# A change to a kernel

A Trainium2 kernel in raw Bass. Each change is traced through the code before it is run; then its result is given, and at the end why.

## The inputs

From the reference program:

~~~python
kernel_name = 'mk_decoder_postln_d2_seqx_r4_8d17c4'
~~~

The reference program's inputs, by name, type and shape:

~~~text
x: float32 [8, 256, 256]
ctx_768: float32 [8, 256, 192]
mask_BxS_bf1: bool [8, 256]
mask_BxS2_bf1: bool [8, 256]
L0_attn_in_proj_w: float32 [1024, 256]
L0_attn_conv_w: float32 [512, 1, 4]
L0_attn_conv_b: float32 [512]
L0_attn_x_proj_w: float32 [33, 512]
L0_attn_dt_proj_w: float32 [512, 1]
L0_attn_dt_proj_b: float32 [512]
L0_attn_A_log: float32 [512, 16]
L0_attn_D: float32 [512]
L0_attn_out_proj_w: float32 [256, 512]
L0_xattn_Wq: float32 [256, 512]
L0_xattn_Wk: float32 [192, 512]
L0_xattn_Wv: float32 [192, 512]
L0_xattn_Wo: float32 [512, 256]
L0_xattn_bo: float32 [256]
L0_ffn_gate_w: float32 [16, 256]
L0_ffn_w1: float32 [16, 256, 1024]
L0_ffn_w2: float32 [16, 1024, 256]
L1_attn_ln1_scale: float32 [256]
L1_attn_ln1_bias: float32 [256]
L1_attn_wq: float32 [256, 16, 16]
L1_attn_wk: float32 [256, 16, 16]
L1_attn_wv: float32 [256, 16, 16]
L1_attn_wo: float32 [16, 16, 256]
L1_attn_ln2_scale: float32 [256]
L1_attn_ln2_bias: float32 [256]
L1_attn_w1: float32 [256, 1024]
L1_attn_b1: float32 [1024]
L1_attn_w2: float32 [1024, 256]
L1_attn_b2: float32 [256]
L1_xattn_Wq: float32 [256, 128]
L1_xattn_Wk: float32 [192, 128]
L1_xattn_Wv: float32 [192, 256]
L1_xattn_W_film_in: float32 [256, 512]
L1_xattn_b_film_in: float32 [512]
L1_xattn_W_film_out: float32 [256, 512]
L1_xattn_b_film_out: float32 [512]
L1_xattn_g_norm_in: float32 [256]
L1_xattn_b_norm_in: float32 [256]
L1_xattn_g_norm_out: float32 [256]
L1_xattn_b_norm_out: float32 [256]
L1_xattn_g_ffn: float32 [256]
L1_xattn_b_ffn: float32 [256]
L1_xattn_W1: float32 [256, 1024]
L1_xattn_b1: float32 [1024]
L1_xattn_W2: float32 [1024, 256]
L1_xattn_b2: float32 [256]
L1_xattn_log_dt: float32 [256]
L1_xattn_A_re: float32 [256, 64]
L1_xattn_A_im: float32 [256, 64]
L1_xattn_C_re: float32 [256, 64]
L1_xattn_C_im: float32 [256, 64]
L1_xattn_D_skip: float32 [256]
L1_xattn_mod_gate: float32 []
L1_ffn_w_q: float32 [256, 2048]
L1_ffn_bn_gamma: float32 [2048]
L1_ffn_bn_beta: float32 [2048]
L1_ffn_keys: float32 [8, 64, 2, 128]
L1_ffn_down_embed: float32 [4096, 256]
L1_ffn_up_embed: float32 [4096, 256]
~~~

## The kernel

This version passes the check below. Parts that the changes do not touch are left out, as marked.

~~~python
from contextlib import ExitStack, contextmanager
import numpy as np
import concourse.bass as bass
from concourse import mybir
P = 128
B, S, D = 8, 256, 256
T = B * S
NT = T // P
KD = D // P
G4 = 512
F32 = mybir.dt.float32
BF16 = mybir.dt.bfloat16
# ... lines 13 to 21 left out
        self.eng, self.sem, self.n, self.base = eng, sem, 0, 0
    def link(self, ins):
        self.n += 1
        ins.then_inc(self.sem, 1)
        self.eng.wait_ge(self.sem, self.base + self.n)
# ... lines 27 to 40 left out
class Stage:
# ... lines 42 to 49 left out
    def sb(self, name, shape, dt=F32):
        return self.ctx.enter_context(self.nc.sbuf_tensor(f"{self.name}_{name}", shape, dt))
    def ps(self, name, shape, dt=F32):
        return self.ctx.enter_context(self.nc.psum_tensor(f"{self.name}_{name}", shape, dt))
    def sem(self, name):
        self.semaphores.append(self.nc.alloc_semaphore(f"{self.name}_{name}"))
        return self.semaphores[-1]
    def block(self):
        return self.nc.Block(f"{self.name}_block")
class Loads:
# ... lines 60 to 67 left out
    def wait(self, eng):
        eng.wait_ge(self.loaded, 16 * len(self.pairs))
class Inputs:
    def __init__(self, nc, name):
        self.nc, self.name, self.buffers, self.pairs = nc, name, ExitStack(), []
    def sb(self, name, shape, dt=F32):
        return self.buffers.enter_context(self.nc.sbuf_tensor(f"{self.name}_{name}", shape, dt, side="right"))
    def ready(self):
        self.loads = Loads(self.nc, f"{self.name}_inputs", self.pairs)
# ... lines 77 to 84 left out
def stage_load(nc, io, X, XT, ident, with_x):
    loads = [(XT[:], io["xT"].rearrange("(k p) t -> p k t", p=P)), (ident[:], io["ident"])]
    loads = Loads(nc, "first", loads + ([load_tokens(io, X)] if with_x else []))
# ... lines 88 to 104 left out
def products(nc, name, jobs, loads, dve_only=False, ahead=(), beside=None, evictor_needs=(), follow=None, joined=()):
# ... lines 106 to 178 left out
def finish_norm(nc, name, X, XT, ident, residual, total=None, base=None, out=None, also=None, eps=EPS5,
# ... lines 180 to 183 left out
    RB, LAG = 4, 3
    with Stage(nc, name) as st:
        R = st.ps("R", [P, RB, 512])
        TP = st.ps("TP", [P, 2, 512])
# ... lines 188 to 272 left out
        self.x, self.out, self.ident = x, out, ident
# ... lines 274 to 283 left out
        ch = Chain(v, self.chain)
# ... lines 285 to 302 left out
def norm_only(nc, name, x, out, XT, ident, base=None, eps=EPS5, scale=None, bias=None, loads=None, ahead=(),
              store=None):
    with Stage(nc, name) as st:
        TP = st.ps("TP", [P, 4, 512])
# ... lines 307 to 319 left out
        with st.block() as block:
# ... lines 321 to 376 left out
            def _(act):
                if loads:
                    loads.wait(act)
                for g in range(NT // GT + 1):
# ... lines 381 to 384 left out
                    if g and XT is not None:
                        for t in range((g - 1) * GT, g * GT):
                            act.wait_ge(turned, t + 1)
                            tok = slice(t * P, (t + 1) * P)
                            if scale is None:
                                act.activation(XT[:, :, tok], TP[:, t % 4, 0:D].rearrange("p (k n) -> p k n", k=KD),
                                               ACT.Copy).then_inc(turned_read, 1)
# ... lines 392 to 396 left out
DI, DS, DC = 512, 16, 4
NBC = 2 * DS + 1
NCH = DI // P
# ... lines 400 to 405 left out
def stage_mamba(nc, io, X, XT, ident, KF, inputs):
    with ExitStack() as outer:
        U = outer.enter_context(nc.sbuf_tensor("mamba_U", [P, NPASS, HALF], F32))
        WO = outer.enter_context(nc.sbuf_tensor("mamba_WO", [P, NCH, D], F32))
        with Stage(nc, "mamba") as st:
# ... lines 411 to 413 left out
            CW = st.sb("CW", [P, NCH, DC])
# ... lines 415 to 419 left out
            with Stage(nc, "mamba_in") as s2:
# ... lines 421 to 446 left out
                with s2.block() as block:
                    @block.sync
                    def _(sp):
# ... lines 450 to 453 left out
                        sp.dma_start(CW[:], io["L0_attn_conv_w"].rearrange("(k p) o n -> p k (o n)", p=P)).then_inc(loaded, 16)
# ... lines 455 to 462 left out
                        x_load.wait(sp)
# ... lines 464 to 525 left out
                    def _(v):
# ... lines 527 to 540 left out
                        for g in range(NG):
                            for c in range(NCH):
# ... lines 543 to 550 left out
                                v.sem_inc(u_read, 1)
# ... lines 552 to 560 left out
            with Stage(nc, "scan") as s3:
# ... lines 562 to 572 left out
                YL = s3.sb("YL", [P, 2, DI])
# ... lines 574 to 576 left out
                TP = s3.ps("TP", [P, SLOTS, DI])
# ... lines 578 to 613 left out
                with s3.block() as block:
                    @block.sync
                    def _(sp):
                        sp.wait_ge(rows_written, 16 * NG)
                        for r in range(NROW):
# ... lines 619 to 621 left out
                            sp.dma_start(BS[:, r % ROWS, :], brows[s:s + 1, g * G4:(g + 1) * G4].to_broadcast([P, G4])).then_inc(b_loaded[r % ROWS], 16)
# ... lines 623 to 680 left out
                    def _(act):
# ... lines 682 to 696 left out
                        def keep(g, tb):
# ... lines 698 to 700 left out
                            act.activation(YS[:, tb, :], YT[:, tb, :], ACT.Copy).then_inc(y_copied, 1)
                        act.wait_ge(c_turned, 1)
                        act.activation(CT[:], TP[:, 0, :].rearrange("p (t s) -> p t s", s=2 * DS)[:, :, DS:], ACT.Copy).then_inc(c_copied, 1)
# ... lines 704 to 790 left out
def stage_xattn(nc, io, X, XT, ident, KF, inputs):
    with Stage(nc, "xa") as st:
# ... lines 793 to 795 left out
        with Stage(nc, "xb") as s1:
            KT = s1.sb("KT", [P, NIN, T])
            V = s1.sb("V", [P, NT, INNER])
            CT, WQ, WK, WV = inputs.CT, inputs.WQ, inputs.WK, inputs.WV
# ... lines 800 to 824 left out
def attention(nc, ident, QT, KT, V, X, BO, out_loads):
    NU = B * NIN
    SCALE = float(DH) ** -0.5
    with Stage(nc, "attn") as st:
# ... lines 829 to 833 left out
        SC = st.ps("SC", [P, 2, 4, S])
        TP = st.ps("TP", [P, 2, 2, S])
# ... lines 836 to 847 left out
        with st.block() as block:
# ... lines 849 to 889 left out
            def _(act):
# ... lines 891 to 898 left out
                def out_copy(m):
                    act.wait_ge(out_ready, m + 1)
                    b, c = m // NIN, m % NIN
                    act.activation(QT[:, c, b * S:(b + 1) * S], OT[:, m % 2, 0:S], ACT.Copy).then_inc(out_copied, 1)
                exps(0)
                for m in range(NU):
# ... lines 905 to 909 left out
                    act.activation(PT[:, m % 2, 0], TP[:, 0], ACT.Copy).then_inc(turned_act, 1)
# ... lines 911 to 914 left out
            def _(pool):
                HALVES = NU // NT
                out_loads.wait(pool)
                for m in range(NU):
# ... lines 919 to 923 left out
                    part = slice(m % HALVES * (D // HALVES), (m % HALVES + 1) * (D // HALVES))
# ... lines 925 to 951 left out
HC_ = CAP // 2
# ... lines 953 to 955 left out
NF = 2 * 2
# ... lines 957 to 961 left out
class ContextProducts:
    RING = 4
    def __init__(self, nc, st, io, tables):
        self.io = io
# ... lines 966 to 972 left out
        self.loads = Loads(nc, "context", load_context(io, self.CT) + load_split(self.WK, io["L1_xattn_Wk"]) + load_split(self.WV, io["L1_xattn_Wv"]))
# ... lines 974 to 977 left out
    def tensor(self, pe):
        self.loads.wait(pe)
# ... lines 980 to 1002 left out
class S4dTables:
    def __init__(self, keep, st, io):
        self.io = io
# ... lines 1006 to 1058 left out
    def exponents(self, v):
        ch = self.small = Chain(v, self.small_chain)
# ... lines 1061 to 1072 left out
        v.tensor_tensor(W[:, 1:4, :], W[:, 1:4, :], W[:, 4:7, :], ALU.subtract).then_inc(self.exponents_ready, 1)
# ... lines 1074 to 1079 left out
        ch = self.small
# ... lines 1081 to 1102 left out
    def gpsimd_program(self, pool):
        ch = Chain(pool, self.pool_chain)
        def wide(x):
            return x.rearrange("p (d o) -> p d o", o=1).to_broadcast([P, D, LO])
        for n, x in enumerate((self.UU, self.U2, self.VV)):
# ... lines 1108 to 1110 left out
            pool.tensor_tensor(x[:], x[:], self.TT[:], ALU.subtract).then_inc(self.fraction_ready, 1)
# ... lines 1112 to 1141 left out
def moe_route(nc, io, X, XT, ident, TO, FROM, WT, dispatch, first_loads, tables):
    with Stage(nc, "route") as st:
# ... lines 1144 to 1179 left out
        with st.block() as block:
# ... lines 1181 to 1216 left out
            def _(v):
# ... lines 1218 to 1241 left out
                v.sem_inc(onehot_ready, 1)
# ... lines 1243 to 1272 left out
def moe_experts(nc, io, ident, dispatch, answers, kernel, tables, context, W1, W2, first_loads):
# ... lines 1274 to 1279 left out
    with Stage(nc, "experts") as st:
# ... lines 1281 to 1286 left out
        TP = st.ps("TP", [P, 512])
        HP = st.ps("HP", [P, 4, 512])
        YT = st.ps("YT", [P, 512])
        YP = st.ps("YP", [HC_, 2, D])
# ... lines 1291 to 1302 left out
        y_ready = st.sem("y_ready")
# ... lines 1304 to 1306 left out
        with st.block() as block:
            @block.sync
            def _(sp):
# ... lines 1310 to 1312 left out
                for e in range(NE):
                    if e >= 2:
                        sp.wait_ge(y_ready, e - 1)
# ... lines 1316 to 1337 left out
            def _(pe):
# ... lines 1339 to 1366 left out
                for e in range(NE):
                    if e >= 2:
                        pe.wait_ge(w_loaded[e % 2], 32 * (e // 2))
                    else:
                        first_loads.wait(pe)
# ... lines 1372 to 1396 left out
                    ins.then_inc(y_ready, 1)
# ... lines 1398 to 1401 left out
            def _(act):
                for e in range(NE):
                    for q in (0, 2):
                        act.wait_ge(hid_ready, 4 * e + q + 1)
                        if e >= 2:
                            act.wait_ge(y_ready, e - 1)
                        out, hid = relu_out(e, q)
                        act.activation(out, hid, ACT.Relu).then_inc(relu_act, 1)
                    act.wait_ge(y_ready, e + 1)
                    if e >= 2:
                        act.wait_ge(y_turned, e - 1)
                    act.activation(YS[:, e % 2].rearrange("p k n -> p (k n)"), YT[:, 0:KD * CAP], ACT.Copy).then_inc(ys_copied, 1)
                    tables.scalar_step(act, e + 1)
            @block.vector
            def _(v):
# ... lines 1417 to 1421 left out
                def answers_out(e):
# ... lines 1423 to 1425 left out
                    v.tensor_copy(YE[:, e % 2], YP[:]).then_inc(y_copied, 1)
# ... lines 1427 to 1430 left out
                for e in range(NE):
                    for q in (1, 3):
                        v.wait_ge(hid_ready, 4 * e + q + 1)
                        if e >= 2:
                            v.wait_ge(y_ready, e - 1)
# ... lines 1436 to 1450 left out
LHC = LH // LC
# ... lines 1452 to 1456 left out
def mlp(nc, name, XT, W1, B1, HT, func, loads, base, B2, ahead):
    with Stage(nc, name) as st:
# ... lines 1459 to 1462 left out
        with st.block() as block:
            @block.tensor
            def _(pe):
                loads.wait(pe)
# ... lines 1467 to 1477 left out
            def _(pool):
                loads.wait(pool)
                add_row(pool, base, B2)
            @block.scalar
            def _(act):
                loads.wait(act)
# ... lines 1484 to 1494 left out
        self.X = X
# ... lines 1496 to 1505 left out
def combine_norms(nc, name, late, X1, XT, ident, GA, ones, rest, scale, bias, loads, ahead):
    GROUPS = (slice(0, 2), slice(2, 6), slice(6, 10), slice(10, 14), slice(14, 16))
    NG = len(GROUPS)
    X, MV, RS, NB = late.X, late.MV, late.RS, late.NB
    with Stage(nc, name) as st:
        TP = st.ps("TP", [P, 4, 512])
# ... lines 1512 to 1524 left out
        with st.block() as block:
# ... lines 1526 to 1539 left out
            def _(v):
                ch = Chain(v, dve_chain)
                for g in range(NG + 1):
# ... lines 1543 to 1555 left out
                    if g:
# ... lines 1557 to 1560 left out
                        for t in tiles(g - 1):
                            v.tensor_scalar(X1[:, t, :], X[:, t, :], MV[:, t, 0:1], RS[:, 1, t:t + 1], ALU.subtract, ALU.mult).then_inc(normed, 1)
# ... lines 1563 to 1573 left out
            def _(act):
                loads.wait(act)
# ... lines 1576 to 1586 left out
def stage_performer(nc, io, X, XT, ident, KF, inputs):
    with Stage(nc, "pf") as st:
        LN = st.sb("LN", [P, 4, KD])
# ... lines 1590 to 1595 left out
        mlp_loads = Loads(nc, "pfmlp", [(W1[:], io["L1_attn_w1"].rearrange("(k p) n -> p k n", p=P)), (B1[:], io["L1_attn_b1"]),
                                        (W2[:], io["L1_attn_w2"].rearrange("(k p) n -> p k n", p=P)), (B2[:], io["L1_attn_b2"])])
        with Stage(nc, "pg") as s1:
# ... lines 1599 to 1602 left out
            WQ = s1.sb("WQ", [P, KD, LQ * P])
# ... lines 1604 to 1609 left out
            loads = Loads(nc, "pfproj", [(WQ[:], io["L1_attn_wq"].rearrange("(k p) n -> p k n", p=P)),
# ... lines 1611 to 1617 left out
            combine_norms(nc, "pfln1", late, X1, XT, ident, GA, VA[:].rearrange("p t h d -> p (t h) d")[:, :, LD:2 * LD], inputs, scale=LN[:, 0, :], bias=LN[:, 1, :],
                          loads=Loads(nc, "pfln1", [(LN[:], io["L1_attn_ln"])]), ahead=[loads])
# ... lines 1620 to 1657 left out
def turn_tiles(nc, name, Y, YT, ident):
    with Stage(nc, name) as st:
        TP = st.ps("TP", [P, 4, 512])
        turned = st.sem("turned")
        read = st.sem("read")
        with st.block() as block:
# ... lines 1664 to 1672 left out
            def _(act):
                for t in range(NT):
                    act.wait_ge(turned, t + 1)
                    act.activation(YT[:, :, t * P:(t + 1) * P], TP[:, t % 4, 0:D].rearrange("p (k n) -> p k n", k=KD), ACT.Copy).then_inc(read, 1)
def performer_core(nc, ident, QT, KT, VA, MASK, AO):
    NU = B * LC
    HALF = LHC // 2
    with Stage(nc, "pfcore") as st:
# ... lines 1681 to 1683 left out
        SC = st.ps("SC", [P, LHC, 512])
        OP = st.ps("OP", [P, 2, 512])
        TP = st.ps("TP", [P, 2, 512])
# ... lines 1687 to 1695 left out
        with st.block() as block:
# ... lines 1697 to 1738 left out
            def _(act):
                def rest(m):
# ... lines 1741 to 1743 left out
                    act.activation(A[:, m % 2, HALF:LHC].rearrange("p h a q -> p h (a q)"), SC[:, HALF:LHC, 0:3 * P], ACT.Copy).then_inc(rest_copied, 1)
                def out_copy(m):
# ... lines 1746 to 1748 left out
                    act.activation(OS[:, m % 2, :], OP[:, m % 2, 0:S], ACT.Copy).then_inc(out_copied, 1)
# ... lines 1750 to 1762 left out
            def _(v):
                ch = Chain(v, dve_chain)
                def norm(m):
                    b, c = m // LC, m % LC
                    v.wait_ge(turned, m + 1)
                    tp = TP[:, m % 2, 0:S].rearrange("p (a h d) -> p a h d", a=2, h=LHC)
# ... lines 1769 to 1773 left out
                    v.tensor_tensor(heads[:, :, :, c % PAR, :],
                                    tp[:, :, :, 0:LD], RD[:].rearrange("p a (h o) -> p a h o", o=1).to_broadcast([P, 2, LHC, LD]),
                                    ALU.mult).then_inc(normed, 1)
                for m in range(NU):
# ... lines 1778 to 1780 left out
                    v.tensor_tensor(A[:, m % 2, 0:HALF].rearrange("p h a q -> p h (a q)"), SC[:, 0:HALF, 0:3 * P],
                                    MASK[:].rearrange("p (o a) q -> p o (a q)", o=1).to_broadcast([P, HALF, 3 * P]), ALU.mult).then_inc(masked, 1)
                    if m >= 3:
                        norm(m - 3)
                for m in range(NU - 3, NU):
                    norm(m)
# ... lines 1787 to 1798 stand in the diff
        B2 = st.sb("B2", [P, D])
        LN = st.sb("LN", [P, 2, KD])
        GB = st.sb("GB", [P, 2, D])
        mlp_loads = Loads(nc, "s4mlp", [(LN[:], io["L1_xattn_ffn_ln"]), (W1, io["L1_xattn_W1"].rearrange("(k p) n -> p k n", p=P)),
                                        (B1[:], io["L1_xattn_b1"]), (W2, io["L1_xattn_W2"].rearrange("(k p) n -> p k n", p=P)),
                                        (B2[:], io["L1_xattn_b2"]), (GB[:], io["L1_xattn_norm_out"])])
        with Stage(nc, "s4c") as s0:
# ... lines 1806 to 1814 stand in the diff
            mlp(nc, "s4mlp", XT, W1, B1, HT, ACT.Gelu, mlp_loads, Z, B2, next_inputs.loads)
            finish_gram(nc, "s4end", X, Z, XT, ident, FO, next_inputs.GS, mlp_product(HT, W2), GB, mlp_loads)
    return next_inputs
def topk_inputs(nc, io):
# ... lines 1819 to 1822 left out
    x.M8 = x.sb("M8", [P, T], U8)
    x.TM8 = x.sb("TM8", [P, NT], U8)
# ... lines 1825 to 1832 stand in the diff
        WI = st.sb("WI", [P, 2, KD, 2 * D])
        BI = st.sb("BI", [1, 2, 2 * D])
# ... lines 1835 to 1837 left out
        for n, name in enumerate(("in", "out")):
            film_pairs += [(WI[:, n], io["L1_xattn_W_film_" + name].rearrange("(k p) n -> p k n", p=P)),
                           (BI[:, n, :], io["L1_xattn_b_film_" + name])]
        film_loads = Loads(nc, "film", film_pairs)
        WQ, KT, V, M8, TM8 = inputs.WQ, inputs.KT, inputs.V, inputs.M8, inputs.TM8
# ... lines 1843 to 1846 left out
        SS = st.sb("SS", [P, RB, XH, S])
        WW = st.sb("WW", [P, 2, XH, S])
        DG = st.sb("DG", [P, XH, P])
        AT = st.sb("AT", [P, 2, 2, P])
        MX = st.sb("MX", [P, 2, XH, TOPK])
        MJ = st.sb("MJ", [P, XH, TOPK])
# ... lines 1853 to 1858 stand in the diff
        queries_ready = st.sem("queries_ready")
        queries_read = st.sem("queries_read")
# ... lines 1861 to 1865 left out
        scores_read = st.sem("scores_read")
# ... lines 1867 to 1879 left out
        pooled_read = st.sem("pooled_read")
        film_ready = st.sem("film_ready")
# ... lines 1882 to 1889 stand in the diff
                film_loads.issue(sp)
                conv_loads.issue(sp)
            @block.tensor
            def _(pe):
                def queries(g):
                    if g >= 2:
                        pe.wait_ge(queries_read, g - 1)
# ... lines 1897 to 1906 stand in the diff
                        ins = pe.matmul(SC[:, h, 0:S], QT[r, n * P:(n + 1) * P], KT[r, b * S:(b + 1) * S], start=True, stop=True,
                                        tile_position=(h * XD, 0))
                    ins.then_inc(scores_ready, 1)
                def turn(n):
                    pe.wait_ge(probs_ready, n + 1)
                    pe.wait_ge(scale_ready, n + 1)
                    if n >= 2:
                        pe.wait_ge(pooled_read, n - 1)
                    for k in range(2):
                        for h in range(XH):
                            ins = pe.matmul(TP[:, n % 2, 0, k * P:(k + 1) * P], SS[:, n % RB, h, k * P:(k + 1) * P], DG[:, h, :],
# ... lines 1918 to 1926 left out
                def film(n, i):
                    pe.wait_ge(pooled_read, n + 1)
                    if n == 0:
                        pe.wait_ge(queries_read, T // G4)
# ... lines 1931 to 1937 stand in the diff
                scores(0)
                queries(1)
# ... lines 1940 to 1942 left out
                film_loads.wait(pe)
                for n in range(NT + 1):
# ... lines 1945 to 1949 left out
                        turn(n - 1)
                    if 2 <= n < NT:
# ... lines 1952 to 1957 stand in the diff
            def _(pool):
                ch = Chain(pool, pool_chain)
                inputs.loads.wait(pool)
                def mask(n):
                    b = n // 2
                    if n % 2 == 0:
                        ch.link(pool.tensor_scalar(MB[:, b % 2], M8[:, b * S:(b + 1) * S], -MASKED, MASKED, ALU.mult, ALU.add))
                    pool.wait_ge(scores_read, n + 1)
                    pool.tensor_tensor(SS[:, n % RB], SS[:, n % RB], MB[:, b % 2].rearrange("p (o q) -> p o q", o=1).to_broadcast([P, XH, S]),
                                       ALU.add).then_inc(masked, 1)
                def selected(n):
                    pool.wait_ge(exps_ready, n + 1)
                    pool.tensor_tensor(SS[:, n % RB], SS[:, n % RB], WW[:, n % 2], ALU.subtract).then_inc(probs_ready, 1)
                def film(n):
                    pool.wait_ge(applied, n + 1)
                    ch.link(pool.tensor_tensor(Z[:, n, :], Z[:, n, :], GB[:, 0, :], ALU.mult))
                    ch.link(pool.tensor_tensor(Z[:, n, :], Z[:, n, :], GB[:, 1, :], ALU.add))
# ... lines 1975 to 1980 stand in the diff
                for n in range(NT + 2):
                    if 1 <= n <= NT:
                        selected(n - 1)
                    if n >= 2:
# ... lines 1985 to 1990 stand in the diff
                    act.wait_ge(queries_ready, g + 1)
                    act.activation(QT[:, g * G4:(g + 1) * G4], FP[:, g % 2, :], ACT.Copy).then_inc(queries_read, 1)
                def scale(n):
                    act.wait_ge(scores_ready, n + 1)
                    if n >= RB:
                        act.wait_ge(turned, n - RB + 1)
                    act.activation(SS[:, n % RB], SC[:, :, 0:S], ACT.Copy, scale=float(XD) ** -0.5).then_inc(scores_read, 1)
                def exp_all(n):
                    act.wait_ge(first_struck, n + 1)
                    act.activation(NM[:, n % 2, :], MX[:, n % 2, :, 0], ACT.Copy, scale=-1.0).then_inc(shift_ready, 1)
                    act.wait_ge(shift_ready, n + 1)
                    for h in range(XH):
                        act.activation(SS[:, n % RB, h, :], SS[:, n % RB, h, :], ACT.Exp, bias=NM[:, n % 2, h:h + 1])
# ... lines 2004 to 2013 left out
                def diagonal(n):
# ... lines 2015 to 2017 left out
                    for h in range(XH):
                        ins = act.activation(DG[:, h, :], ident[:, 0:P], ACT.Copy, scale=SM[:, n % 2, h:h + 1])
                    ins.then_inc(scale_ready, 1)
                def apply(n):
                    if n == 0:
                        act.wait_ge(norm_ready, 1)
                    act.activation(Z[:, n, :], X[:, n, :], ACT.Identity, scale=RS[:, n:n + 1], bias=NB[:, n:n + 1]).then_inc(applied, 1)
                def film(n):
                    act.wait_ge(film_ready, 2 * n + 1)
                    if n >= 2:
                        act.wait_ge(updated, n - 1)
                    act.activation(FI[:, n % 2, 0:D], FP[:, 0, 0:D], ACT.Identity, scale=GATE[:], bias=ident[:, ONES:ONES + 1])
                    act.activation(FI[:, n % 2, D:2 * D], FP[:, 0, D:2 * D], ACT.Copy, scale=GATE[:]).then_inc(film_in_read, 1)
                def film_out(n):
                    act.wait_ge(film_ready, 2 * n + 2)
                    act.activation(FO[:, n, :], FP[:, 1, :], ACT.Copy, scale=GATE[:]).then_inc(film_out_read, 1)
                def turned_out(n):
                    act.wait_ge(turned, n + 1)
# ... lines 2036 to 2042 stand in the diff
                act.wait_ge(stats_ready, 1)
                act.activation(RS[:], MV[:, :, 1], ACT.Sqrt, bias=ident[:, EPS5:EPS5 + 1]).then_inc(std_ready, 1)
# ... lines 2045 to 2047 left out
                film_loads.wait(act)
                for n in range(NT + 2):
# ... lines 2050 to 2061 left out
                    if n < NT:
                        sums(n)
                    if n >= 2:
# ... lines 2065 to 2070 stand in the diff
                def norm_stats():
                    for t in range(NT):
                        ins = v.bn_stats(raw[:, t, :], X[:, t, :])
# ... lines 2074 to 2082 left out
                def inverse(n):
                    v.wait_ge(sums_ready, n + 1)
                    ch.link(v.reciprocal(SM[:, n % 2, :], SM[:, n % 2, :]))
                    v.scalar_tensor_tensor(SM[:, n % 2, :], SM[:, n % 2, :], 1.0 / XH, TM8[:, n:n + 1].to_broadcast([P, XH]),
                                           ALU.mult, ALU.mult).then_inc(inverse_ready, 1)
                inputs.loads.wait(v)
# ... lines 2089 to 2091 left out
                for n in range(NT):
# ... lines 2093 to 2097 left out
                    for r in range(LAST + 1):
# ... lines 2099 to 2115 left out
                        for i, pair in enumerate(PAIRS):
# ... lines 2117 to 2124 left out
                            elif r == 0 and i:
                                ins.then_inc(first_struck, 1)
                            else:
# ... lines 2128 to 2145 stand in the diff
        shift_ready = st.sem("shift_ready")
        y_ready = st.sem("y_ready")
        y_read = st.sem("y_read")
# ... lines 2149 to 2152 left out
        turned_read = st.sem("turned_read")
        dve_chain = st.sem("dve_chain")
        pool_chain = st.sem("pool_chain")
# ... lines 2156 to 2161 stand in the diff
            def _(sp):
# ... lines 2163 to 2184 stand in the diff
                        j, t = 2 * m + a, tile_of(m, a)
                        pe.wait_ge(normed, j + 1)
                        if j >= 2:
                            pe.wait_ge(turned_read, j - 1)
# ... lines 2189 to 2199 stand in the diff
                turn(2 * NP - 2)
                turn(2 * NP - 1)
            @block.gpsimd
            def _(pool):
                ch = Chain(pool, pool_chain)
# ... lines 2205 to 2225 stand in the diff
                def std(m):
                    act.wait_ge(stats_ready, m + 1)
                    act.activation(RS[:, m], MV[:, m, :, 1], ACT.Sqrt, bias=ident[:, EPS5:EPS5 + 1]).then_inc(std_ready, 1)
                def turned_out(m):
                    for a in range(2):
                        j, t = 2 * m + a, tile_of(m, a)
                        act.wait_ge(turned, j + 1)
                        for k in range(KD):
                            ins = act.activation(XT[:, k, t * P:(t + 1) * P], TP[:, j % 2, k * P:(k + 1) * P], ACT.Identity,
                                                 scale=LN[:, 0, k:k + 1], bias=LN[:, 1, k:k + 1])
                        ins.then_inc(turned_read, 1)
                for pr in range(NP):
# ... lines 2238 to 2241 left out
                    std(2 * pr + 1)
                turned_out(2 * NP - 2)
                turned_out(2 * NP - 1)
# ... lines 2245 to 2258 stand in the diff
                    pr, h = divmod(m, 2)
                    v.wait_ge(y_ready, m + 1)
                    z = tiles(Z, pr)[:, :, h, :]
                    fo = tiles(FO, pr)[:, :, h, :]
                    v.scalar_tensor_tensor(z, fo[:, :, 0:D], 1.0, YP[:, h], ALU.add, ALU.mult).then_inc(y_read, 1)
# ... lines 2264 to 2266 left out
                    for a in range(2):
                        ins = v.bn_stats(raw[:, m, a, :], Z[:, tile_of(m, a), :])
# ... lines 2269 to 2272 left out
                def apply(m):
                    v.wait_ge(stats_ready, m + 1)
                    v.wait_ge(std_ready, m + 1)
                    ch.link(v.reciprocal(RS[:, m], RS[:, m]))
                    for a in range(2):
# ... lines 2278 to 2292 stand in the diff
HK = PH * PK
J2 = NK // 2
GW_ = D + 2
# ... lines 2296 to 2300 left out
def stage_peer(nc, io, X, XT, ident, KF, inputs):
    with Stage(nc, "pe") as st:
# ... lines 2303 to 2307 left out
        peer_sides(nc, XT, ident, SV, IV, expert_loads, inputs)
        inputs.free()
# ... lines 2310 to 2321 left out
def finish_gram(nc, name, X, Z, XT, ident, XC, GS, residual, affine, needs):
    LATE = 4
    with Stage(nc, name) as st:
        R = st.ps("R", [P, 2, 512])
        TP = st.ps("TP", [P, 2, 512])
# ... lines 2327 to 2351 left out
        with st.block() as block:
            @block.tensor
            def _(pe):
# ... lines 2355 to 2373 left out
                needs.wait(pe)
# ... lines 2375 to 2385 left out
            def _(v):
                ch = Chain(v, dve_chain)
                def total(t):
                    v.wait_ge(residual_ready, t + 1)
                    v.tensor_tensor(Z[:, t, :], R[:, t % 2, 0:D], Z[:, t, :], ALU.add).then_inc(residual_read, 1)
# ... lines 2391 to 2393 left out
                def norm(t):
# ... lines 2395 to 2397 left out
                    v.tensor_scalar(Z[:, t, :], Z[:, t, :], MV[:, 0, t, 0:1], RS[:, 0, t:t + 1], ALU.subtract, ALU.mult).then_inc(normed, 1)
# ... lines 2399 to 2403 left out
                def norm2(t):
# ... lines 2405 to 2407 left out
                    v.tensor_scalar(X[:, t, :], X[:, t, :], MV[:, 1, t, 0:1], RS[:, 1, t:t + 1], ALU.subtract, ALU.mult).then_inc(normed2, 1)
# ... lines 2409 to 2418 left out
            def _(pool):
                ch = Chain(pool, pool_chain)
                needs.wait(pool)
                pool.memset(XC[:, :, D:GW_], 1.0).then_inc(ones_ready, 1)
                for t in range(NT + 4):
                    if t < NT:
                        pool.wait_ge(normed, t + 1)
                        ch.link(pool.tensor_tensor(Z[:, t, :], Z[:, t, :], affine[:, 0, :], ALU.mult))
                        pool.tensor_tensor(Z[:, t, :], Z[:, t, :], affine[:, 1, :], ALU.add).then_inc(affine_done, 1)
                    u = t - 4
                    if u >= 0:
# ... lines 2430 to 2432 left out
                        pool.tensor_tensor(XC[:, u, 0:D], X[:, u, :], ROW[:], ALU.subtract).then_inc(centered, 1)
            @block.scalar
            def _(act):
                for t in range(NT + 4):
# ... lines 2437 to 2443 left out
                    if u >= 0:
                        act.wait_ge(turned, u + 1)
                        act.activation(XT[:, :, u * P:(u + 1) * P], TP[:, u % 2, 0:D].rearrange("p (k n) -> p k n", k=KD),
                                       ACT.Copy).then_inc(turned_read, 1)
                        if u == 0:
                            act.wait_ge(row_ready, 1)
                            act.activation(ROW[:], RP[:, 0:D], ACT.Copy, scale=1.0 / P).then_inc(row_copied, 1)
# ... lines 2451 to 2454 left out
def peer_sides(nc, XT, ident, SV, IV, expert_loads, inputs):
# ... lines 2456 to 2462 left out
    with Stage(nc, "sides") as st:
        WQ, WQT, KEYS, BN, SPLIT, GS = inputs.WQ, inputs.WQT, inputs.KEYS, inputs.BN, inputs.SPLIT, inputs.GS
# ... lines 2465 to 2483 left out
        TP = st.ps("TP", [P, KD, CK])
# ... lines 2485 to 2509 left out
        with st.block() as block:
# ... lines 2511 to 2514 left out
            def _(pe):
# ... lines 2516 to 2557 left out
                inputs.loads.wait(pe)
# ... lines 2559 to 2573 left out
            def _(act):
# ... lines 2575 to 2577 left out
                def copies(g):
# ... lines 2579 to 2582 left out
                    act.activation(BH[0:3, 0, :], BP[0:3, 0:CK], ACT.Copy).then_inc(bias_copied, 1)
                    act.wait_ge(folded, g + 1)
                    act.activation(WT_[:, g % 2], WTP[:], ACT.Copy).then_inc(folded_copied, 1)
                    act.wait_ge(rest_ready, g + 1)
                    act.activation(BH[0:3, 1, :], BX[0:3, :], ACT.Copy).then_inc(rest_copied, 1)
                    act.wait_ge(turned, g + 1)
                    act.activation(WP[:, :, g * CK:(g + 1) * CK], TP[:], ACT.Copy).then_inc(turned_copied, 1)
# ... lines 2590 to 2593 left out
            def _(v):
# ... lines 2595 to 2608 left out
                def scales(g):
# ... lines 2610 to 2614 left out
                    v.tensor_tensor(SHIFT[:, cs(g)], BN[:, 1, cs(g)], MEAN[:, cs(g)], ALU.subtract).then_inc(affine_ready, 1)
# ... lines 2616 to 2634 left out
                inputs.loads.wait(v)
# ... lines 2636 to 2656 left out
            def _(pool):
                def scale_keys(g):
                    pool.wait_ge(affine_ready, 2 * g + 2)
                    pool.tensor_copy(T3[:, cs(g), :], SHIFT[:, cs(g)].rearrange("p (c o) -> p c o", o=1).to_broadcast([P, CG, 3])).then_inc(shift_ready, 1)
# ... lines 2661 to 2668 left out
                inputs.loads.wait(pool)
# ... lines 2670 to 2676 left out
def peer_experts(nc, io, X, XT, ident, SV, IV, DOWN, UP, expert_loads):
# ... lines 2678 to 2680 left out
    NP = J2 // 2
# ... lines 2682 to 2692 left out
    with Stage(nc, "ex") as st:
# ... lines 2694 to 2728 left out
        with st.block() as block:
# ... lines 2730 to 2734 left out
            def _(pe):
# ... lines 2736 to 2770 left out
                expert_loads.wait(pe)
# ... lines 2772 to 2789 left out
            def _(act):
                for b in range(NB):
                    for q in range(NP):
# ... lines 2793 to 2800 left out
                        if q == TURN_AT * PU + PU - 1:
                            n = turn_place(b, 0)
                            act.wait_ge(hidden, n + 1)
                            act.activation(KEYS[:, b % 2, 0:2, :], HP[:, n % 2], ACT.Copy).then_inc(hidden_read, 1)
                            act.wait_ge(hidden, n + 2)
                            act.activation(KEYS[:, b % 2, 2, :], HP[:, (n + 1) % 2, 0, :], ACT.Copy).then_inc(hidden_read, 1)
# ... lines 2807 to 2824 left out
            def _(v):
# ... lines 2826 to 2843 left out
                def pick(b, a):
# ... lines 2845 to 2852 left out
                    if a == TB - 1:
                        v.tensor_tensor(PR[:], TV[:], TV[:, :, 0:1].to_broadcast([P, N, PK]), ALU.subtract).then_inc(picked, 1)
# ... lines 2855 to 2876 left out
                def probabilities(b):
# ... lines 2878 to 2885 left out
                    v.tensor_tensor(DUP[:, 2, :, 1, :], pr, h16, ALU.subtract).then_inc(arranged, 1)
# ... lines 2887 to 2914 left out
FIRST_INPUTS = {stage_xattn: xattn_inputs, stage_s4d: topk_inputs, stage_peer: sides_inputs}
# ... lines 2916 to 2921 left out
def build(nc, io, out, stages=None):
    io = dict(io)
    io["topk_keys"] = nc.dram_tensor("topk_keys", (P, T), F32).ap()
    io["topk_values"] = nc.dram_tensor("topk_values", (P, NT, D), F32).ap()
    with nc.sbuf_tensor("X", [P, NT, D], F32) as X, nc.sbuf_tensor("XT", [P, KD, T], F32) as XT, \
            nc.sbuf_tensor("ident", [P, NI], F32) as ident, ExitStack() as until_peer:
        KF = until_peer.enter_context(nc.sbuf_tensor("KF", [P, NF, D], F32))
# ... lines 2929 to 2932 left out
        inputs = None
        for stage in stages:
            if stage is stage_peer:
                until_peer.close()
            if inputs is None and stage in FIRST_INPUTS:
                inputs = FIRST_INPUTS[stage](nc, io)
                issue_inputs(nc, inputs)
            inputs = stage(nc, io, X, XT, ident, KF, inputs)
# ... lines 2941 to 2951 left out
def layouts(inputs):
    a = {k: np.asarray(v) for k, v in inputs.items()}
    io = {}
# ... lines 2955 to 3003 left out
    forward = np.stack([np.cos(angle).reshape(S, 2, P), -np.sin(angle).reshape(S, 2, P)], axis=2).reshape(S, NF, P)
# ... lines 3005 to 3023 left out
    io = {name: nc.dram_tensor(f"in_{name}", a.shape, mybir.dt.from_np(a.dtype), kind="ExternalInput").ap()
          for name, a in arrays.items()}
# ... lines 3026 to 3029 left out
~~~

## The check

Each version is built for the chip and then run in the instruction-level simulator with its race detector on. The run must end, and the outputs must be finite and agree with the reference within bounds. A version can fail by a data race, a semaphore race, a deadlock, NaN or inf, wrong values, a read of memory that it has not written, or a refusal by the build. The simulator fills memory that was never written with NaN and refuses most reads of bytes that still belong to an earlier tile.

## Change 1, to the kernel above

~~~diff
--- before.py
+++ after.py
@@ -1787,12 +1787,14 @@
 XH, XD = 4, 32
 TOPK = 32
 MASKED, TAKEN = -3e38, -3.4e38
+CTR = 4
 def stage_s4d(nc, io, X, XT, ident, KF, inputs):
     with Stage(nc, "s4") as st:
         Z = st.sb("Z", [P, NT, D])
         FO = st.sb("FO", [P, NT, 2 * D])
         CW = st.sb("CW", [P, 2 * KD * HID])
-        CTT = CW[:].rearrange("p (k t) -> p k t", k=KD)
+        CTT = CW[:, 0:CTR * KD * P].rearrange("p (k t) -> p k t", k=KD)
+        XS = CW[:, CTR * KD * P:].rearrange("p (b q d) -> p b q d", q=NF, d=D)
         W1 = CW[:, 0:KD * HID].rearrange("p (k n) -> p k n", k=KD)
         W2 = CW[:, KD * HID:2 * KD * HID].rearrange("p (c d) -> p c d", c=NHID)
         B1 = st.sb("B1", [P, 1, NHID])
@@ -1806,9 +1808,12 @@
             DFT = s0.sb("DFT", [P, 2, NF, P])
             INV = s0.sb("INV", [P, NF, 2, P])
             SK = s0.sb("SK", [P, D])
+            YF2 = s0.sb("YF", [P, NF // 2, 2, 2, D])
+            pairs_in_XT = XT[:].rearrange("p f (r c b d) -> p r f c b d", r=2, c=2, b=2)
+            YF = [pairs_in_XT[:, 0], pairs_in_XT[:, 1], YF2[:]]
             conv_loads = Loads(nc, "cv", [(DFT[:], io["dft"]), (INV[:], io["dft_inverse"]), (SK[:], io["L1_xattn_D_skip"])])
-            topk_attention(nc, io, X, XT, ident, CTT, Z, FO, conv_loads, inputs)
-            s4d_convolve(nc, DFT, INV, SK, KF, X, Z, FO, XT, ident, LN, conv_loads, mlp_loads)
+            topk_attention(nc, io, X, XT, ident, CTT, XS, Z, FO, DFT, SK, KF, YF, conv_loads, inputs)
+            s4d_convolve(nc, DFT, INV, KF, YF, X, Z, FO, XT, ident, LN, mlp_loads)
         with Stage(nc, "s6") as s1:
             HT = s1.sb("HT", [P, NHID, T])
             next_inputs = sides_inputs(nc, io)
@@ -1825,8 +1830,9 @@
     x.pairs = [(x.WQ[:], io["L1_xattn_Wq"].rearrange("(k p) n -> p k n", p=P)), (x.KT[:], io["topk_keys"]), (x.V[:], io["topk_values"]),
                (x.M8[:], io["vision_mask"]), (x.TM8[:], io["text_mask"])]
     return x.ready()
-def topk_attention(nc, io, X, XT, ident, CTT, Z, FO, conv_loads, inputs):
-    RB = 3
+def topk_attention(nc, io, X, XT, ident, CTT, XS, Z, FO, DFT, SK, KF, YF, conv_loads, inputs):
+    RB, XB = 3, 3
+    DFT_LAG, PROD_LAG, SKIP_AT = 3, 5, 2
     with Stage(nc, "tk") as st:
         QT = st.sb("QT", [P, T])
         MB = st.sb("MB", [P, 2, S])
@@ -1853,6 +1859,7 @@
         NM = st.sb("NM", [P, 2, XH])
         SM = st.sb("SM", [P, 2, XH])
         FI = st.sb("FI", [P, 2, 2 * D])
+        PA = st.sb("PA", [P, 2, NF // 2, D])
         SC = st.ps("SC", [P, XH, 512])
         TP = st.ps("TP", [P, 2, 2, D])
         FP = st.ps("FP", [P, 2, 2 * D])
@@ -1882,8 +1889,13 @@
         film_in_read = st.sem("film_in_read")
         film_out_read = st.sem("film_out_read")
         updated = st.sem("updated")
+        spectrum_ready = st.sem("spectrum_ready")
+        spectrum_read = st.sem("spectrum_read")
+        multiplied = st.sem("multiplied")
         pool_chain = st.sem("pool_chain")
         dve_chain = st.sem("dve_chain")
+        def half_at(n, lag):
+            return n - lag if 0 <= n - lag < 2 * (B - 2) else None
         with st.block() as block:
             @block.sync
             def _(sp):
@@ -1897,10 +1909,22 @@
                     for k in range(KD):
                         ins = pe.matmul(FP[:, g % 2, :], WQ[:, k, :], XT[:, k, g * G4:(g + 1) * G4], start=(k == 0), stop=(k == KD - 1))
                     ins.then_inc(queries_ready, 1)
+                def transform(i):
+                    b, ft = divmod(i, 2)
+                    if i == 0:
+                        conv_loads.wait(pe)
+                    pe.wait_ge(updated, 2 * b + 2)
+                    pe.wait_ge(scores_read, min(NT, i + DFT_LAG + 3))
+                    for q in (2 * ft, 2 * ft + 1):
+                        for h in range(2):
+                            ins = pe.matmul(SC[:, q, S:S + D], DFT[:, h, q, :], Z[:, 2 * b + h, :], start=(h == 0), stop=(h == 1))
+                    ins.then_inc(spectrum_ready, 1)
                 def scores(n):
                     pe.wait_ge(queries_read, n // 4 + 1)
                     if n:
                         pe.wait_ge(scores_read, n)
+                    if half_at(n - 3, DFT_LAG) is not None:
+                        pe.wait_ge(spectrum_read, half_at(n - 3, DFT_LAG) + 1)
                     b = n // 2
                     for h in range(XH):
                         r = slice(h * XD, (h + 1) * XD)
@@ -1931,7 +1955,7 @@
                     else:
                         pe.wait_ge(film_out_read if i else film_in_read, n)
                     for k in range(KD):
-                        pe.matmul(FP[:, i, :], CTT[:, k, n * P:(n + 1) * P], WI[:, i, k, :], start=(k == 0), stop=False)
+                        pe.matmul(FP[:, i, :], CTT[:, k, n % CTR * P:(n % CTR + 1) * P], WI[:, i, k, :], start=(k == 0), stop=False)
                     add_bias(pe, ident, FP[:, i, :], BI[:, i, :]).then_inc(film_ready, 1)
                 inputs.loads.wait(pe)
                 queries(0)
@@ -1952,6 +1976,8 @@
                         film(n - 2, 1)
                     if n:
                         pool_context(n - 1)
+                        if half_at(n, DFT_LAG) is not None:
+                            transform(half_at(n, DFT_LAG))
                         film(n - 1, 0)
                 film(NT - 1, 1)
             @block.gpsimd
@@ -1975,6 +2001,21 @@
                     pool.wait_ge(film_in_read, n + 1)
                     ch.link(pool.tensor_tensor(Z[:, n, :], Z[:, n, :], FI[:, n % 2, 0:D], ALU.mult))
                     pool.tensor_tensor(Z[:, n, :], Z[:, n, :], FI[:, n % 2, D:2 * D], ALU.add).then_inc(updated, 1)
+                def spectra(x):
+                    return x.rearrange("p (f c) d -> p f c d", c=2)
+                def skip():
+                    conv_loads.wait(pool)
+                    real = spectra(KF[:])[:, :, 0, :]
+                    ch.link(pool.tensor_tensor(real, real, SK[:].rearrange("p (o d) -> p o d", o=1).to_broadcast([P, NF // 2, D]), ALU.add))
+                def multiply(i):
+                    b, part = divmod(i, 2)
+                    pool.wait_ge(spectrum_read, 2 * b + 2)
+                    x, k = spectra(XS[:, b % XB]), spectra(KF[:])
+                    y = YF[b // 2][:, :, part, b % 2, :]
+                    pool.tensor_tensor(PA[:, 0], x[:, :, 0, :], k[:, :, part, :], ALU.mult)
+                    ch.link(pool.tensor_tensor(PA[:, 1], x[:, :, 1, :], k[:, :, 1 - part, :], ALU.mult))
+                    ch.link(pool.tensor_tensor(y, PA[:, 0], PA[:, 1], ALU.add if part else ALU.subtract))
+                    pool.sem_inc(multiplied, 1)
                 mask(0)
                 mask(1)
                 film_loads.wait(pool)
@@ -1985,6 +2026,10 @@
                         film(n - 2)
                     if n + 2 < NT:
                         mask(n + 2)
+                    if n == SKIP_AT:
+                        skip()
+                    if half_at(n, PROD_LAG) is not None:
+                        multiply(half_at(n, PROD_LAG))
             @block.scalar
             def _(act):
                 def queries(g):
@@ -2036,7 +2081,13 @@
                     act.activation(AT[:, n % 2], TP[:, n % 2, 0, :].rearrange("p (k q) -> p k q", k=2), ACT.Copy).then_inc(turned_read, 1)
                 def pooled_out(n):
                     act.wait_ge(pooled, n + 1)
-                    act.activation(CTT[:, :, n * P:(n + 1) * P], TP[:, n % 2, 1, :].rearrange("p (c q) -> p c q", c=KD), ACT.Copy).then_inc(pooled_read, 1)
+                    act.activation(CTT[:, :, n % CTR * P:(n % CTR + 1) * P], TP[:, n % 2, 1, :].rearrange("p (c q) -> p c q", c=KD), ACT.Copy).then_inc(pooled_read, 1)
+                def spectrum_out(i):
+                    b, ft = divmod(i, 2)
+                    act.wait_ge(spectrum_ready, i + 1)
+                    if b >= XB:
+                        act.wait_ge(multiplied, 2 * (b - XB) + 2)
+                    act.activation(XS[:, b % XB, 2 * ft:2 * ft + 2, :], SC[:, 2 * ft:2 * ft + 2, S:S + D], ACT.Copy).then_inc(spectrum_read, 1)
                 queries(0)
                 scale(0)
                 queries(1)
@@ -2065,6 +2116,8 @@
                         film_out(n - 2)
                     if 1 <= n <= NT:
                         pooled_out(n - 1)
+                    if half_at(n, DFT_LAG) is not None:
+                        spectrum_out(half_at(n, DFT_LAG))
             @block.vector
             def _(v):
                 ch = Chain(v, dve_chain)
@@ -2128,18 +2181,17 @@
                                 struck[i] = ch.mark(ins)
                 inverse(NT - 1)
     inputs.free()
-def s4d_convolve(nc, DFT, INV, SK, KF, X, Z, FO, XT, ident, LN, loads, next_loads):
+def s4d_convolve(nc, DFT, INV, KF, YF, X, Z, FO, XT, ident, LN, next_loads):
     NP = B // 2
     with Stage(nc, "cv") as st:
         MM = st.sb("MM", [P, 2, 4, 2, D])
-        YF = st.sb("YF", [P, 2, NF, 2, D])
+        YL = st.sb("YL", [P, NF // 2, 2, 2, D])
         raw = st.sb("raw", [P, 2 * NP, 2, 6])
         MV = st.sb("MV", [P, 2 * NP, 2, 2])
         RS = st.sb("RS", [P, 2 * NP, 2])
         XF = st.ps("XF", [P, NF, 2, D])
         YP = st.ps("YP", [P, 2, 2, D])
         TP = st.ps("TP", [P, 2, 512])
-        skip_ready = st.sem("skip_ready")
         xf_ready = st.sem("xf_ready")
         prod_ready = st.sem("prod_ready")
         prod_used = st.sem("prod_used")
@@ -2156,6 +2208,8 @@
         with st.block() as block:
             def tiles(buf, pr):
                 return buf[:, 4 * pr:4 * pr + 4, :].rearrange("p (b h) d -> p b h d", h=2)
+            def pair_of(pr):
+                return YF[pr] if pr < NP - 1 else YL[:]
             def tile_of(m, a):
                 return m // 2 * 4 + 2 * a + m % 2
             @block.sync
@@ -2163,22 +2217,20 @@
                 next_loads.issue(sp)
             @block.tensor
             def _(pe):
-                loads.wait(pe)
                 def forward(pr):
                     for ft in range(2):
                         for q in (2 * ft, 2 * ft + 1):
-                            if pr:
-                                pe.wait_ge(prod_ready, 2 * (pr - 1) + ft + 1)
                             for h in range(2):
                                 ins = pe.matmul(XF[:, q], DFT[:, h, q, :], tiles(Z, pr)[:, :, h, :], start=(h == 0), stop=(h == 1))
                         ins.then_inc(xf_ready, 1)
                 def inverse(pr):
-                    pe.wait_ge(prod_used, 2 * (pr + 1))
+                    if pr == NP - 1:
+                        pe.wait_ge(prod_used, 2)
                     for h in range(2):
                         if pr:
                             pe.wait_ge(y_read, 2 * (pr - 1) + h + 1)
                         for q in range(NF):
-                            ins = pe.matmul(YP[:, h], INV[:, q, h, :], YF[:, pr % 2, q], start=(q == 0), stop=(q == NF - 1))
+                            ins = pe.matmul(YP[:, h], INV[:, q, h, :], pair_of(pr)[:, q // 2, q % 2], start=(q == 0), stop=(q == NF - 1))
                         ins.then_inc(y_ready, 1)
                 def turn(m):
                     for a in range(2):
@@ -2189,11 +2241,10 @@
                         for k in range(KD):
                             ins = pe.transpose(TP[:, j % 2, k * P:(k + 1) * P], FO[:, t, k * P:(k + 1) * P], ident[:, 0:P])
                         ins.then_inc(turned, 1)
-                forward(0)
                 for pr in range(NP):
-                    if pr + 1 < NP:
-                        forward(pr + 1)
                     inverse(pr)
+                    if pr == 0:
+                        forward(NP - 1)
                     if pr:
                         turn(2 * pr - 2)
                         turn(2 * pr - 1)
@@ -2205,21 +2256,14 @@
                 def shift(pr):
                     part = FO[:, 4 * pr:4 * pr + 4, D:2 * D]
                     pool.tensor_tensor(part, part, X[:, 4 * pr:4 * pr + 4, :], ALU.add).then_inc(shift_ready, 1)
-                loads.wait(pool)
-                real = KF[:].rearrange("p (f c) d -> p f c d", c=2)[:, :, 0, :]
-                pool.tensor_tensor(real, real, SK[:].rearrange("p (o d) -> p o d", o=1).to_broadcast([P, NF // 2, D]),
-                                   ALU.add).then_inc(skip_ready, 1)
                 shift(0)
-                for pr in range(NP):
-                    if pr >= 2:
-                        pool.wait_ge(y_ready, 2 * (pr - 1))
-                    for ft in range(2):
-                        n = 2 * pr + ft
-                        pool.wait_ge(prod_ready, n + 1)
-                        ch.link(pool.tensor_tensor(YF[:, pr % 2, 2 * ft], MM[:, n % 2, 0], MM[:, n % 2, 1], ALU.subtract))
-                        pool.tensor_tensor(YF[:, pr % 2, 2 * ft + 1], MM[:, n % 2, 2], MM[:, n % 2, 3], ALU.add).then_inc(prod_used, 1)
-                    if pr + 1 < NP:
-                        shift(pr + 1)
+                shift(1)
+                for ft in range(2):
+                    pool.wait_ge(prod_ready, ft + 1)
+                    ch.link(pool.tensor_tensor(YL[:, ft, 0], MM[:, ft, 0], MM[:, ft, 1], ALU.subtract))
+                    pool.tensor_tensor(YL[:, ft, 1], MM[:, ft, 2], MM[:, ft, 3], ALU.add).then_inc(prod_used, 1)
+                shift(2)
+                shift(3)
             @block.scalar
             def _(act):
                 next_loads.wait(act)
@@ -2245,14 +2289,11 @@
             @block.vector
             def _(v):
                 ch = Chain(v, dve_chain)
-                def multiply(pr):
+                def multiply():
                     for ft in range(2):
-                        n = 2 * pr + ft
-                        v.wait_ge(xf_ready, n + 1)
-                        if n >= 2:
-                            v.wait_ge(prod_used, n - 1)
+                        v.wait_ge(xf_ready, ft + 1)
                         for i, (x, k) in enumerate(((0, 0), (1, 1), (0, 1), (1, 0))):
-                            ins = v.tensor_tensor(MM[:, n % 2, i], XF[:, 2 * ft + x],
+                            ins = v.tensor_tensor(MM[:, ft, i], XF[:, 2 * ft + x],
                                                   KF[:, 2 * ft + k:2 * ft + k + 1, :].to_broadcast([P, 2, D]), ALU.mult)
                         ins.then_inc(prod_ready, 1)
                 def film(m):
@@ -2278,15 +2319,13 @@
                         t = tile_of(m, a)
                         v.tensor_scalar(FO[:, t, 0:D], Z[:, t, :], MV[:, m, a, 0:1], RS[:, m, a:a + 1],
                                         ALU.subtract, ALU.mult).then_inc(normed, 1)
-                v.wait_ge(skip_ready, 1)
-                multiply(0)
                 for pr in range(NP):
-                    if pr + 1 < NP:
-                        multiply(pr + 1)
                     for m in (2 * pr, 2 * pr + 1):
                         film(m)
                         if m:
                             apply(m - 1)
+                        if m == 1:
+                            multiply()
                 apply(2 * NP - 1)
 PH, PK, NK = 8, 8, 64
 NC_ = 2 * PH
~~~

### Trace

1. The diff, hunk by hunk.
   - Constant `CTR = 4`. `CTT` shrinks to a ring in `CW`, and `XS` takes the rest of `CW`.
   - `YF2` is new. `YF` lists two views of `XT` plus `YF2`.
   - `topk_attention` gains operands, `PA`, the semaphores `spectrum_ready`, `spectrum_read` and `multiplied`, and `half_at`.
   - PE gains `transform` into `SC[:, q, S:S + D]` and a wait in `scores`. `film` indexes `n % CTR`.
   - Pool gains `skip` and `multiply`.
   - ACT gains `spectrum_out`, and `pooled_out` uses the ring.
   - `s4d_convolve` transforms only the last pair, into `YL`. It drops `skip_ready`, its `loads.wait` calls and the per-pair product loop.

2. Shapes. The old `CTT` view had t = T = 2048 and KD = 2, so `CW` holds 4096 floats. The ring takes 4·2·128 = 1024. `XS` gets 3072 = 3·4·256, so its first dim is 3 = `XB`. `XT` per f is 2048 = r2·c2·b2·256, so `YF[0]` covers tokens 0..1023 and `YF[1]` covers 1024..2047, in both k rows. `YF[b // 2][:, :, part, b % 2, :]` is [P,2,256], which matches `PA[:, 0]`. `pair_of(pr)[:, q // 2, q % 2]` is [P,2,256], 512 contiguous floats. All agree.

3. Arithmetic of `multiply`. For part 0 it forms x0·k0 − x1·k1. For part 1 it forms x0·k1 + x1·k0. The old `MM` list `((0, 0), (1, 1), (0, 1), (1, 0))` gave the same two results. Batches b = 0..5 come from i = 0..11 (`2 * (B - 2)` = 12). Batches 6 and 7 go to `YL`. Every pair is covered once.

4. Does `transform` collide in the SC banks? Each `SC[:, h]` is one 2 KiB bank, and the new half shares it with the scores. `transform(i)` waits `scores_read >= min(16, i+6)`, and at loop n = i+3 that is n+3, so scores 0..n+2 have been read. `scores(n+3)` waits `spectrum_read >= half_at(n, 3) + 1`, so it follows `spectrum_out(n-3)`. Thus neither writer meets the other's reader. At the tail, `scores(15)` waited for 10 reads. `transform(10)` and `transform(11)` wait for 16 score reads. The spectrum columns `S:S + D` of their banks were last read by `spectrum_out(8)` and `spectrum_out(9)`, both counted. `spectrum_out(10)` reads banks 0 and 1 while `transform(11)` writes 2 and 3. This is the bank rule of the Trainium skill's PSUM page, and it is kept.

5. Do the start flags hurt? The same page says a start clears the written-bits of the whole bank. The scores are single matmuls with start and stop, and each transform column group opens and closes in sequence on PE. No open group shares the bank.

6. Does `transform` deadlock? The call of `scores(n+2)` in PE loop n is in omitted lines. `half_at(n - 3, ...)` and `mask(n + 2)` both agree with that place, but the call itself is unseen. `transform(0)` at n=3 needs `updated >= 2`. Pool `film(1)` runs in its loop 3 after `selected(2)`, which PE's `turn(2)` already needed. Pool `film(1)` needs `film_in_read` 2, from `film_ready` 3, and PE issued `film(1, 0)` in loop 2. For i=6, n=9, b=3, `updated >= 8` is pool `film(7)` at loop 9, again fed by PE loop 8. The last, i=11 at n=14, needs 12, which is pool loop 13. No cycle appears.

7. ACT and Pool counts. `multiply(0)` at pool loop 5 waits `spectrum_read` 2, which ACT gives at loop 4. `spectrum_out(6)` at ACT loop 9 waits `multiplied` 2, given by pool loops 5 and 6. `spectrum_out(10)` at loop 13 waits 6, given by pool loop 10. `multiply(11)` is at n=16, inside `range(NT + 2)`. Slot reuse in `XS` is closed by the `multiplied` wait.

8. Is the first `PA` product ordered? It has no link of its own, but the second is linked before the third reads both. By the GPSIMD page, an instruction completes when all eight cores are done, and each core runs its own queue in order. So the second's count covers the first. The third is also linked before `pool.sem_inc(multiplied, 1)`, so that increment follows landed data.

9. `XT` as a destination. Could `queries` still be reading it? PE `film(0, ·)` waits `queries_read` for all four groups. `updated`, `transform`, `spectrum_read` and `multiply` all follow that. In the convolve, ACT rewrites `XT` after `turned`. `turn(0)` is issued after `inverse(0)` and `inverse(1)`, and the tensor page states that matmuls complete in program order. Both views have been consumed by then.

10. CTT ring. `pooled_out(n)` overwrites slot n%4, last read by `film(n-4, 1)` at PE loop n−2. It waits `pooled >= n+1`, posted by `pool_context(n)` in PE loop n+1, so the older reads are complete. `W1` and `W2` are loaded into `CW` only by `next_loads.issue(sp)` in the later block.

11. Removed waits. `DFT` and `INV` were awaited by PE in `transform(0)`, and `SK` by Pool in `skip`. `skip` is linked at n=2, before `multiply(0)` at n=5. DVE reads `KF` one block later.

12. Convolve by hand. PE runs inverse 0, forward 3, inverse 1, turns 0 and 1, inverse 2, turns 2 and 3, inverse 3, and the rest. DVE runs film 0, film 1, apply 0, `multiply()`, film 2. `multiply()` needs `xf_ready` 2, posted before inverse 1. Pool gives `prod_used` 2, which inverse 3 awaits. `turn(1)` needs `apply(1)` after `film(2)`, fed by inverse 1's first half. `shift(0)` and `shift(1)` come before the product waits, and `shift(2)` is first needed by film 4, after `multiply()`. `Z` of pair 3 is changed by DVE only after `y_ready` 7, past `forward(3)`. No hang or hazard appears.

13. Space while `tk` is open, in bytes. X, XT and KF give 36864. Z, FO and CW add 65536. B1, B2, LN and GB add 3120. DFT, INV, SK and YF add 17408. QT, MB, WI and BI add 22528. SS, WW, DG, AT, MX and MJ add 26112. NM, SM, FI and PA add 8256. The inputs WQ (taken as 1024), KT, V, M8 and TM8 add 27664. The sum is 207488 against about 208 KiB usable (224 − 16 KiB). That leaves about 5,300 for `ident`, the statistics buffers and other omitted allocations, whose sizes are not printed. The total cannot be finished, so this stays a residual risk.

14. PSUM. In topk, SC takes 4 banks, TP 2 and FP 2. In the convolve, XF takes 4, YP 2 and TP 2. Neither grew. Pool's new operands are all SBUF.

15. Weighing. No printed line leads to a fault. The riskiest access is the transform in the unused half of the score banks, closed by `pe.wait_ge(scores_read, min(NT, i + DFT_LAG + 3))` and the `spectrum_read` wait in `scores`. The remaining doubts are the unfinished SBUF total and the unseen place of `scores(n+2)`. The forecast is that the version passes.

Verdict before the run: it passes the check (chance of passing: 83 in 100).

### Result

The version passed the check. It also gave the right result on a Trainium2 chip.

## Why change 1 passed

A near version deadlocked:

~~~text
DeadlockException: Deadlock detected!
simulate(): machine quiescent with 26 timeline(s) still parked — deadlock:
  Core 0: PE is stuck at I-13408 (Matmult, kernel.py:1920): tk_scores_read (Sem116) is 16 and must be >= 17. Everything found on this core that adds to it has run; ACT I-14308 (Activation, kernel.py:2042) is the last in program order.
  Core
~~~

From that version to this one:

~~~diff
--- before.py
+++ after.py
@@ -1915,5 +1915,5 @@
                         conv_loads.wait(pe)
                     pe.wait_ge(updated, 2 * b + 2)
-                    pe.wait_ge(scores_read, i + DFT_LAG + 3)
+                    pe.wait_ge(scores_read, min(NT, i + DFT_LAG + 3))
                     for q in (2 * ft, 2 * ft + 1):
                         for h in range(2):
~~~

The easiest place to break is the guard in `transform`, which shares each `SC` bank with the scores. `pe.wait_ge(scores_read, min(NT, i + DFT_LAG + 3))` keeps the PE write away from ACT's read in `scale`. In the other direction, `scores` waits for `spectrum_read`, so a score matmul does not meet `spectrum_out`.

`scale` increments `scores_read` once per tile, which is 16 in all. `half_at` admits i from 0 to 11, since `2 * (B - 2)` is 12. Without the cap, the wait asks for 6 at i = 0, 16 at i = 10 and 17 at i = 11.

The near version stopped exactly there: `tk_scores_read` "is 16 and must be >= 17", and everything that adds to it had run. The two versions differ only in the `min(NT, ...)`. With the cap, `transform(11)` waits for all 16 reads, after which no score read of the banks remains.

The deciding rule comes from the code, with the message confirming it: a wait must not exceed the total its increments can reach. The PSUM page gives the reason for having the wait: two engines on one bank and quadrant at once collide.

The trace in hindsight. The forecast was right. Step 4 decided it: it used `min(16, i+6)` and set both `transform(10)` and `transform(11)` at 16 score reads, which the code confirms. It did not say that the uncapped value would be 17, the one count that hangs.

Step 13's sum recounts to 207488, leaving about 5,300 of about 208 KiB, but it rested on omitted allocations; the result settles that the space suffices. Step 6 rested on the unprinted place of `scores(n+2)`; the pass settles that this order does not hang. The correct result on the chip was observed separately from the simulator pass.

To carry over. When a lagged loop waits for a counter to run ahead of its own index, compute the target at the last trip and compare it with the counter's final total, here 17 against 16 without the cap.
